# A change to a kernel

A Trainium2 kernel in raw Bass. Each change is traced through the code before it is run; then its result is given, and at the end why.

## The inputs

From the reference program:

~~~python
kernel_name = 'mk_gnn_resnorm_d2_gnn_r32_6c0a6a'
~~~

The reference program's inputs, by name, type and shape:

~~~text
x: float32 [3125, 128]
src: int32 [50000]
dst: int32 [50000]
edge_weight: float32 [50000]
L0_gnn_W_msg: float32 [128, 128]
L0_gnn_b_msg: float32 [128]
L0_gnn_W_ih: float32 [384, 128]
L0_gnn_W_hh: float32 [384, 128]
L0_gnn_b_ih: float32 [384]
L0_gnn_b_hh: float32 [384]
L1_gnn_We0: float32 [256, 128]
L1_gnn_be0: float32 [128]
L1_gnn_Wn0: float32 [256, 128]
L1_gnn_bn0: float32 [128]
L1_gnn_We1: float32 [384, 128]
L1_gnn_be1: float32 [128]
L1_gnn_Wn1: float32 [256, 128]
L1_gnn_bn1: float32 [128]
L1_gnn_We2: float32 [384, 128]
L1_gnn_be2: float32 [128]
L1_gnn_Wn2: float32 [256, 128]
L1_gnn_bn2: float32 [128]
~~~

## The kernel

This version passes the check below. Parts that the changes do not touch are left out, as marked.

~~~python
from contextlib import ExitStack
import concourse.bass as bass
from concourse import mybir
F32 = mybir.dt.float32
BF16 = mybir.dt.bfloat16
F16 = mybir.dt.float16
I32 = mybir.dt.int32
U8 = mybir.dt.uint8
U32 = mybir.dt.uint32
ALU = mybir.AluOpType
ACT = mybir.ActivationFunctionType
AXIS_X = mybir.AxisListType.X
P = 128
NODES = 3125
EDGES = 50000
D = 128
GRU_STEPS = 5
EPS = 1e-5
WINDOWS = -(-NODES // P)
PADDED = WINDOWS * P
LAST = NODES - (WINDOWS - 1) * P
TILES = -(-EDGES // P)
TCH = 4
SPANS = 8
SPAN = -(-NODES // SPANS)
SPAN_COLS = -(-SPAN // 4) * 4
BAND = P // SPANS
BANDS = -(-NODES // BAND)
BAND_STEPS = EDGES // P + BANDS
HOT_BATCH = 8
BAND_ROOM = -(-BAND_STEPS // HOT_BATCH) * HOT_BATCH
SPAN_MUL, SPAN_SHIFT = 1341, 19
QUAD = 4
QUADS = -(-(EDGES // P + WINDOWS) // QUAD)
STEPS = QUADS * QUAD
SORT_STEPS = 128
SORT_QUADS = 43
SORT_TILES = SORT_QUADS * QUAD
REST_STEPS = STEPS - SORT_STEPS
REST_QUADS = REST_STEPS // QUAD
SLOTS = SORT_QUADS + REST_QUADS
TRIPLES = REST_QUADS // 2
EXTRA_EVERY = TRIPLES // (SORT_QUADS - TRIPLES)
ALL_TILES = 759
ROW_SLOTS = 4
X_EARLY = 5
RECORD = 5
HOT_CHUNKS = (0, 8, 24, 48, REST_QUADS)
CHUNK = 512
CHUNKS = -(-NODES // CHUNK)
NO_NODE = 4095
class Marks:
    def __init__(self, sem, base=0):
        self.sem, self.base, self.n = sem, base, 0
    def on(self, ins):
        self.n += 1
        ins.then_inc(self.sem, 1)
        return self.base + self.n
def build(nc, x, xT, src, dst, edge_weight, W_msgT, b_msg, W_ihT, W_hhT, b_ih, b_hh,
          We0, be0, Wn0, bn0, We1, be1, Wn1, bn1, We2, be2, Wn2, bn2, out, debug=None):
    ctx = ExitStack()
    with ctx:
        psum = ctx.enter_context(nc.psum_tensor("psum", [P, 8, CHUNK], F32))
        def sb(name, shape, dt):
            return ctx.enter_context(nc.sbuf_tensor(name, shape, dt))
        keep = {
            "ident": sb("ident", [P, P], F32),
            "ones": sb("ones", [P, P], F32),
            "lane_f": sb("lane_f", [P, 1], F32),
            "col_f": sb("col_f", [P, P], F32),
            "list_i": sb("list_i", [1, SORT_QUADS, 4 * QUAD], I32),
            "over_i": sb("over_i", [1, 1], I32),
            "record_of": sb("record_of", [P, SORT_STEPS, RECORD], F32),
        }
        keep["sorted_in"] = keep["record_of"][:].rearrange("p s f -> p (s f)")[:, 0:SORT_TILES * 3].rearrange(
            "p (j f) -> p j f", f=3)
        keep["placed"] = ctx.enter_context(nc.semaphore("placed"))
        keep["sorted_got"] = ctx.enter_context(nc.semaphore("sorted_got"))
        hT = sb("hT", [P, PADDED], F32)
        dst_rows = nc.dram_tensor("dst_rows", (STEPS * P,), BF16, kind="Internal").ap()
        records = nc.dram_tensor("records", ((ALL_TILES + SORT_STEPS) * P, RECORD), F32, kind="Internal").ap()
        keep["records"] = records
        tables = [nc.dram_tensor(f"{name}_table", (P, STEPS), dt, kind="Internal").ap()
                  for name, dt in (("src", I32), ("dst", F32), ("weight", F32))]
        with ExitStack() as l0:
            def l0_sb(name, shape, dt):
                return l0.enter_context(nc.sbuf_tensor(name, shape, dt))
            keep["place_i"] = l0_sb("place_i", [P, SORT_STEPS], I32)
            keep["band_i"] = l0_sb("band_i", [1, BAND_ROOM], I32)
            keep["band_end"] = l0_sb("band_end", [1, BANDS], I32)
# ... lines 91 to 112 left out
        keep["hot_in"] = [ctx.enter_context(nc.semaphore(f"hot_in{i}")) for i in range(len(HOT_CHUNKS) - 1)]
        keep["w_ab"] = sb("w_ab", [P, 2 * D], F32)
        keep["b_rep_e"] = sb("b_rep_e", [P, D], F32)
        keep["first_in"] = ctx.enter_context(nc.semaphore("first_in"))
# ... lines 117 to 122 left out
def clear_semaphores(nc):
    used = sorted(int(n) for n in nc.released_uncleared_semaphores)
    with nc.Block() as block:
        @block.sync
        def _(sp):
            start = 0
            for i in range(1, len(used) + 1):
                if i == len(used) or used[i] != used[i - 1] + 1:
                    sp.sem_clear(range(used[start], used[i - 1] + 1))
                    start = i
def step_tables(nc, src, dst, edge_weight, l0_inputs, psum, keep, hT, params, dst_rows, tables):
    xT, W_msgT, b_msg, W_ihT, W_hhT, b_ih, b_hh = l0_inputs
    with ExitStack() as ctx:
        def sb(name, shape, dt):
            return ctx.enter_context(nc.sbuf_tensor(name, shape, dt))
        def sem(name):
            return ctx.enter_context(nc.semaphore(name))
        W = WINDOWS
# ... lines 141 to 149 left out
        H_PARTS = 3
# ... lines 151 to 156 left out
        HALF = BANDS // 2
        OTHERS = W - 1
# ... lines 159 to 177 left out
        S, T = SORT_STEPS, SORT_TILES
# ... lines 179 to 203 left out
        SORT_BANK, CHAINED = 7, 4
# ... lines 205 to 226 left out
        def over_banks(bank, n):
            return psum[:, bank:bank + 2, :].rearrange("p b c -> p (b c)")[:, 0:n]
# ... lines 229 to 247 left out
        def largest(v, to, of):
            return v.on(nc.vector.tensor_reduce(to, of, AXIS_X, ALU.max, apply_absolute_value=True))
        def largest_of_h(v, i):
            a, b = (c * NODES // H_PARTS for c in (i, i + 1))
            largest(v, h_parts[:, i:i + 1], hT[:, a:b])
# ... lines 253 to 333 left out
        def _(dve):
            v = Marks(vec)
            def after(ins):
                dve.wait_ge(vec, v.on(ins))
# ... lines 338 to 393 left out
            v.on(nc.vector.tensor_copy(band_of[:], over_banks(1, BAND_ROOM)))
            v.on(nc.vector.tensor_scalar(keep["ident"][:], keep["col_f"][:], keep["lane_f"][:, 0:1],
                                         None, ALU.is_equal))
            done["ident"] = v.n
            dve.wait_ge(picked, 1)
            dve.wait_ge(vec, v.n)
# ... lines 400 to 414 left out
            for i, by in enumerate((4.0, 1.0)):
                v.on(nc.vector.tensor_scalar(row_of[:, i, :], keep["ident"][0:W, 0:W], by, None, ALU.mult))
            dve.wait_ge(iotas, 4)
            v.on(nc.vector.tensor_copy(blocks_h[:], keep["span_h"][:, 1:1 + W].unsqueeze(2).broadcast_to([P, W, 2])))
# ... lines 419 to 459 left out
        def _(pe):
            ones = keep["ones"]
            def over_tiles(out, lhsT, rhs, n=1):
                for q in range(TCH):
                    for i in range(n):
                        mm = nc.tensor.matmul(out, lhsT(q, i), rhs(q), start=(q == 0 and i == 0),
                                              stop=(q == TCH - 1 and i == n - 1))
                return mm
            pe.wait_ge(vec, done["full"])
# ... lines 469 to 501 left out
            for q in range(TCH):
                n = min(P, STEPS - q * P)
                nc.tensor.transpose(psum[0:n, q, 0:P], dst_e[:, q * P:q * P + n],
                                    keep["ident"][:]).then_inc(turned, 1)
            def below(i):
                a = i * CHAINED
                n = min(CHAINED, W - a)
                return a, n, psum[:, i, 0:n * S]
            chains = -(-W // CHAINED)
            def rank_in_tile(*which):
                for i in which:
                    a, n, o = below(i)
                    nc.tensor.matmul(o, above_h[:], in_block[:, a:a + n, :].rearrange("p k s -> p (k s)"),
                                     start=True, stop=False)
# ... lines 516 to 545 left out
            for i in range(chains):
# ... lines 547 to 549 left out
                for k in range(n):
                    for part in range(2):
                        mm = nc.tensor.matmul(psum[:, i, k * S:(k + 1) * S],
                                              row_of[:, part, a + k:a + k + 1].broadcast_to([W, P]),
                                              base_part[0:W, part, :], start=False,
                                              stop=(k == n - 1 and part == 1))
                mm.then_inc(ranked, 1)
        @block.sync
# ... lines 558 to 590 left out
def build_adjacency(nc, psum, keep, adj):
    with ExitStack() as ctx:
        def sb(name, shape, dt):
            return ctx.enter_context(nc.sbuf_tensor(name, shape, dt))
        def sem(name):
            return ctx.enter_context(nc.semaphore(name))
        MOVES, BATCHES, STAGES, BANKS, AT_ONCE, PE_AT_ONCE, AT_A_TIME = 12, 3, 6, 8, 28, 28, 4
        span_h, key_h, place_f = keep["span_h"], keep["key_h"], keep["place_f"]
        src_hot = sb("src_hot", [P, MOVES, SPAN_COLS], F16)
        SIDE = 2
# ... lines 601 to 614 left out
        def _(pool):
            nc.gpsimd.memset(zeros[:], 0.0).then_inc(zeroed, 1)
            pool.wait_ge(zeroed, 1)
            last = (BANDS - 1) % SPANS * BAND + BAND
            nc.gpsimd.memset(adj[last:P, WINDOWS - 1, :], 0.0).then_inc(zeroed, 1)
# ... lines 620 to 681 left out
        def _(sp):
            for g in range(BANDS):
                a = g % SPANS * BAND
                sp.wait_ge(staged, g + 1)
                sp.dma_start(adj[a:a + BAND, g // SPANS, :].rearrange("d (a b) -> d a b", a=SPANS),
                             stage[:, g % STAGES, :]).then_inc(laid[g % STAGES], 16)
            for i in range(STAGES):
                sp.wait_ge(laid[i], 16 * len(range(i, BANDS, STAGES)))
            sp.wait_ge(zeroed, 2)
def chunk_width(c):
    return min(CHUNK, NODES - c * CHUNK)
def group_tiles(g):
    return range(4 * g, min(4 * g + 4, WINDOWS))
def gated_steps(nc, psum, keep, hT, params, adj):
    with ExitStack() as ctx:
        def sb(name, shape, dt):
            return ctx.enter_context(nc.sbuf_tensor(name, shape, dt))
        def sem(name):
            return ctx.enter_context(nc.semaphore(name))
# ... lines 701 to 726 left out
        M_BANKS, AGG_BANK = (0, 1, 2), 3
        R_BANK, Z_BANK, IN_BANK, HN_BANK = 4, 5, 6, 7
        AHEAD = len(M_BANKS)
        EARLY = 5
        listing = sem("listing")
        EXPONENT, TOP, TWICE = 0x7F800000, float((127 + 127 + 14) << 23), float((127 + 127) << 23)
# ... lines 733 to 735 left out
        def _(pool):
            first = keep["list_f"].rearrange("p (i m) f -> p i m f", m=QUAD)
            blocks, windows = (keep["list_i"][:, :, h * QUAD:(h + 1) * QUAD] for h in range(2))
            for s in range(SORT_STEPS):
                nc.gpsimd.indirect_dma_start(
                    out=keep["records"],
                    out_offset=bass.IndirectOffsetOnAxis(ap=keep["place_i"][:, s:s + 1].bitcast(U32), axis=0),
                    in_=keep["record_of"][:, s, :], in_offset=None).then_inc(keep["placed"], 16)
            pool.wait_ge(keep["sorted_got"], 32)
            nc.gpsimd.tensor_copy(blocks, first[:, :, :, 0]).then_inc(listing, 1)
            nc.gpsimd.tensor_copy(windows, first[:, :, :, 1]).then_inc(listing, 1)
            pool.wait_ge(listing, 2)
        @block.sync
        def _(sp):
            sp.wait_ge(keep["placed"], 16 * SORT_STEPS)
            with nc.allow_non_contiguous_dma(reason="a lane's record of every tile"):
                sp.dma_start(keep["sorted_in"][:],
                             keep["records"][0:SORT_TILES * P, 0:3].rearrange("(j p) f -> p j f", p=P)
                             ).then_inc(keep["sorted_got"], 16)
                sp.dma_start(keep["list_f"],
                             keep["records"][0:SORT_TILES * P, 3:5].rearrange("(j p) f -> p j f", p=P)[0:1, :, :]
                             ).then_inc(keep["sorted_got"], 16)
        @block.vector
        def _(dve):
            m = Marks(setup)
            def after(ins):
                dve.wait_ge(setup, m.on(ins))
# ... lines 763 to 765 left out
            after(nc.vector.tensor_reduce(of_all[:], psum[0:3, R_BANK, 0:P], AXIS_X, ALU.max))
            at["spread3"] = m.on(nc.vector.tensor_scalar(spread3[:], keep["ident"][0:3, 0:3], of_all[:, 0:1],
                                                         None, ALU.mult))
            dve.wait_ge(limit, 2)
# ... lines 770 to 782 left out
            def scale(s, g):
                k = len(group_tiles(g))
                dve.wait_ge(messages, s * CHUNKS + g + 1)
                nc.vector.scalar_tensor_tensor(
                    out=scaled_m[:, g % 2, 0:k * P].rearrange("p (t d) -> p t d", d=P),
                    in0=psum[:, M_BANKS[g % AHEAD], 0:k * P].rearrange("p (t d) -> p t d", d=P),
                    scalar=scales[:, 0:1], in1=b_rep[:].unsqueeze(1).broadcast_to([P, k, D]),
                    op0=ALU.mult, op1=ALU.add).then_inc(scaled, 1)
            def split(s, g):
                k = len(group_tiles(g))
                dve.wait_ge(high, s * CHUNKS + g + 1)
                nc.vector.tensor_tensor(parts[:, 4 * g:4 * g + k, 1, :],
                                        scaled_m[:, g % 2, 0:k * P].rearrange("p (t d) -> p t d", d=P),
                                        parts[:, 4 * g:4 * g + k, 0, :], ALU.subtract).then_inc(low, 1)
            def split_groups(s, groups):
                if groups[0] or not isinstance(s, int):
                    dve.wait_ge(low, s * CHUNKS + groups[0])
                scale(s, groups[0])
                for g in groups[1:]:
                    if g >= 2:
                        dve.wait_ge(low, s * CHUNKS + g - 1)
                    scale(s, g)
                    split(s, g - 1)
                split(s, groups[-1])
# ... lines 807 to 827 left out
            def step(s, last):
                first = s * CHUNKS
                split_groups(s, range(EARLY, CHUNKS))
                with dve.Fori(0, CHUNKS - 2) as c:
                    gate(first + c + 1, bass.ds(c * CHUNK, CHUNK), CHUNK)
                if not last:
                    split_groups(s + 1, range(AHEAD))
                c = CHUNKS - 1
                gate(first + c, slice((c - 1) * CHUNK, c * CHUNK), CHUNK)
                if not last:
                    split_groups(s + 1, range(AHEAD, EARLY))
                gate(first + c + 1, slice(c * CHUNK, NODES), chunk_width(c))
# ... lines 840 to 844 left out
        def _(pe):
            def make_messages(s, g):
                pe.wait_ge(h_new, s * CHUNKS + g + 1)
                if g >= AHEAD:
                    pe.wait_ge(scaled, s * CHUNKS + g - AHEAD + 1)
                for i, t in enumerate(group_tiles(g)):
                    mm = nc.tensor.matmul(psum[:, M_BANKS[g % AHEAD], i * P:(i + 1) * P],
                                          hT[:, t * P:(t + 1) * P], w_msg[:], start=True, stop=True)
                mm.then_inc(messages, 1)
            def sum_over(cols, n_cols, windows):
                for w in windows:
                    for part in range(2):
                        mm = nc.tensor.matmul(psum[:, AGG_BANK, 0:n_cols], parts[:, w, part, :],
                                              adj[:, w, cols], start=(w == 0 and part == 0),
                                              stop=(w == WINDOWS - 1 and part == 1))
                return mm
            def sum_chunk(at, cols, n_cols):
                pe.wait_ge(agg_out, at - 1)
                sum_over(cols, n_cols, range(WINDOWS)).then_inc(summed, 1)
            def gate_products(at, slot, cols, n_cols):
                pe.wait_ge(h_new, at + CHUNKS - 1)
                for bank, g, alone in ((R_BANK, 0, False), (Z_BANK, 1, False), (HN_BANK, 2, True)):
                    nc.tensor.matmul(psum[:, bank, 0:n_cols], w_hh[:, g * D:(g + 1) * D], hT[:, cols],
                                     start=True, stop=alone)
                pe.wait_ge(agg_out, at)
                for bank, g, alone in ((R_BANK, 0, False), (Z_BANK, 1, False), (IN_BANK, 2, True)):
                    mm = nc.tensor.matmul(psum[:, bank, 0:n_cols], w_ih[:, g * D:(g + 1) * D],
                                          agg[:, slot, 0:n_cols], start=alone, stop=True)
                mm.then_inc(gates, 1)
            nc.tensor.transpose(psum[0:3, R_BANK, 0:P], params["largest"][:], keep["ident"][:]).then_inc(limit, 1)
            make_messages(0, 0)
            pe.wait_ge(setup, at["spread3"])
            nc.tensor.matmul(psum[:, Z_BANK, 0:3], keep["ones"][0:3, :], spread3[:],
                             start=True, stop=True).then_inc(limit, 1)
            def sum_groups(s, groups, to_make):
                for g in groups:
                    pe.wait_ge(low, s * CHUNKS + g + 1)
                    mm = sum_over(slice(0, CHUNK), CHUNK, group_tiles(g))
                    if g + AHEAD in to_make:
                        make_messages(s, g + AHEAD)
                return mm
            def start_step(s, first=0):
                for g in range(first, AHEAD):
                    make_messages(s, g)
            def step(s, last):
# ... lines 890 to 896 left out
                for c in range(CHUNKS - 2, CHUNKS):
                    sum_chunk(first + c + 1, slice(c * CHUNK, c * CHUNK + chunk_width(c)), chunk_width(c))
                    if c + 1 == CHUNKS and not last:
                        start_step(s + 1)
                    gate_products(first + c, (c - 1) % 2, slice((c - 1) * CHUNK, c * CHUNK), CHUNK)
# ... lines 902 to 912 left out
            def split(s, g):
                k = len(group_tiles(g))
                act.wait_ge(scaled, s * CHUNKS + g + 1)
                nc.scalar.activation(parts[:, 4 * g:4 * g + k, 0, :],
                                     scaled_m[:, g % 2, 0:k * P].rearrange("p (t d) -> p t d", d=P),
                                     ACT.Copy).then_inc(high, 1)
            def take_sum(at, slot, n_cols):
                act.wait_ge(summed, at)
                nc.scalar.activation(agg[:, slot, 0:n_cols], psum[:, AGG_BANK, 0:n_cols],
                                     ACT.Copy, scale=scales[:, 1:2]).then_inc(agg_out, 1)
            def gate(at, n_cols):
                act.wait_ge(gates, at)
                act.wait_ge(h_new, at + CHUNKS - 1)
                nc.scalar.activation(r[:, 0:n_cols], psum[:, R_BANK, 0:n_cols], ACT.Sigmoid,
                                     bias=b_rz[:, 0:1]).then_inc(r_on, 1)
                nc.scalar.activation(z[:, 0:n_cols], psum[:, Z_BANK, 0:n_cols], ACT.Sigmoid,
                                     bias=b_rz[:, 1:2]).then_inc(z_on, 1)
                act.wait_ge(n_pre, at)
                nc.scalar.activation(n[:, 0:n_cols], n[:, 0:n_cols], ACT.Tanh,
                                     bias=b_i[:, 2:3]).then_inc(n_on, 1)
# ... lines 933 to 960 left out
def load_hot(engine, hot_all, hot_in, dst_rows, i):
    a, b = HOT_CHUNKS[i] * QUAD * P, HOT_CHUNKS[i + 1] * QUAD * P
    skip = SORT_STEPS * P
    engine.dma_start(hot_all[:, a:b], dst_rows[skip + a:skip + b].rearrange("(a n) -> a n", a=1)
                     .broadcast_to([P, b - a])).then_inc(hot_in[i], 16)
def add_and_norm(nc, tag, v, base, result, psum, keep, hT, dst_rows=None, first_loads=()):
    with ExitStack() as ctx:
        def sb(name, shape, dt):
            return ctx.enter_context(nc.sbuf_tensor(name + tag, shape, dt))
        def sem(name):
            return ctx.enter_context(nc.semaphore(name + tag))
        BATCHES = (range(0, 1), range(1, 3), range(3, 5), range(5, 7))
# ... lines 973 to 988 left out
        def tiles(batch):
            return range(group_tiles(batch[0])[0], group_tiles(batch[-1])[-1] + 1)
        def halves(batch):
            half = -(-len(tiles(batch)) // 2)
            return tiles(batch)[0:half], tiles(batch)[half:]
        def scaled_by(tile):
            on_dve, on_act = ([t for batch in BATCHES for t in halves(batch)[i] if t <= tile] for i in range(2))
            return len(on_dve), len(on_act)
        def parts(dram, batch):
            a, b = tiles(batch)[0], tiles(batch)[-1] + 1
            whole = min(b, full)
            yield v[:, a:whole, :], dram[a * P:whole * P, :].rearrange("(t p) d -> p t d", p=P)
            if b > full:
                yield v[0:LAST, full, :], dram[full * P:NODES, :]
# ... lines 1003 to 1024 left out
        def _(pe):
            for g in range(CHUNKS):
                for i, t in enumerate(group_tiles(g)):
                    mm = nc.tensor.transpose(psum[:, g, i * P:(i + 1) * P], hT[:, t * P:(t + 1) * P],
                                             keep["ident"][:])
                mm.then_inc(turned, 1)
            if result is None:
                for g in range(CHUNKS):
# ... lines 1033 to 1035 left out
                    for i, t in enumerate(group_tiles(g)):
                        mm = nc.tensor.transpose(psum[:, g, i * P:(i + 1) * P], v[:, t, :],
                                                 keep["ident"][:])
                    mm.then_inc(back, 1)
        @block.vector
# ... lines 1041 to 1072 left out
        def _(act):
            nc.scalar.preload_act_table(ACT.Sqrt)
            for b, batch in enumerate(BATCHES):
                ts = slice(tiles(batch)[0], tiles(batch)[-1] + 1)
                act.wait_ge(vec, at[b])
                nc.scalar.activation(spread[:, ts], spread[:, ts], ACT.Sqrt).then_inc(rooted, 1)
                if b == 0 and dst_rows is not None:
                    for i in range(len(HOT_CHUNKS) - 2):
                        load_hot(nc.scalar, keep["hot_all"], keep["hot_in"], dst_rows, i)
# ... lines 1082 to 1093 left out
def edge_layers(nc, weights, psum, keep, hT, dst_rows, tables, debug):
    with ExitStack() as ctx:
        def sb(name, shape, dt):
            return ctx.enter_context(nc.sbuf_tensor(name, shape, dt))
# ... lines 1098 to 1104 left out
            "rows": sb("rows", [P, ROW_SLOTS, QUAD * P], F32),
        }
        t["dst_rows"] = dst_rows
        t["rows_in"] = [ctx.enter_context(nc.semaphore(f"rows{j}")) for j in range(ROW_SLOTS)]
        t["over_row_in"] = [ctx.enter_context(nc.semaphore(f"over_row_in{i}")) for i in range(len(weights))]
        t["sorted_rows"] = nc.dram_tensor("sorted_rows", (SORT_TILES, 2, P), U8, kind="Internal").ap()
# ... lines 1111 to 1114 left out
        p_dram = nc.dram_tensor("p_dram", (NODES, D), F32, kind="Internal").ap()
        e_dram = [nc.dram_tensor(f"e{i}_dram", (SLOTS, P, QUAD * P), F32, kind="Internal").ap()
                  for i in range(2)]
        over_dram = [nc.dram_tensor(f"over{i}_dram", (ALL_TILES - SORT_TILES, P, P), F32, kind="Internal").ap()
# ... lines 1119 to 1136 left out
            def _(pe):
                node.tensor(pe)
            @block.scalar
            def _(act):
                node.scalar(act)
def weight_loads(t, update, products):
    loads = []
    if update is not None:
        Wn, bn = update
        loads += [(t["w_n"][:], Wn.rearrange("(h p) d -> p h d", p=P)),
                  (t["b_n"][:], bn.rearrange("(p a) -> p a", a=1))]
    if products is not None:
        We, be = products
        loads += [(t["w_ab"][:, 0:D], We[0:D, :]), (t["w_ab"][:, D:2 * D], We[D:2 * D, :]),
                  (t["b_rep_e"][:], be.rearrange("(a n) -> a n", a=1).broadcast_to([P, D]))]
    return loads
def gather_rows(nc, rows, t, p_dram, b, m):
    s = b * QUAD + m
    nc.gpsimd.indirect_dma_start(
        out=rows[:, b % ROW_SLOTS, m * D:(m + 1) * D], out_offset=None, in_=p_dram,
        in_offset=bass.IndirectOffsetOnAxis(ap=t["src_i"][:, s:s + 1].bitcast(U32), axis=0),
    ).then_inc(t["rows_in"][b % ROW_SLOTS], 16)
class NodeStage:
    def __init__(self, ctx, nc, tag, update, products, psum, hT, t, p_dram, tables=None, keep=None):
        def sb(name, shape, dt):
            return ctx.enter_context(nc.sbuf_tensor(name + tag, shape, dt))
        def sem(name):
            return ctx.enter_context(nc.semaphore(name + tag))
        RESIDUES = 2
# ... lines 1166 to 1183 left out
        BANKS, TURN_BANK = 8, 7
        STORES = ((0, 2), (2, 4), (4, 6))
        def p_bank(g):
            return (g - 1) % BANKS if update else g
        def q_bank(g):
            return (g - 2) % BANKS if update else g
        def tiles(g):
            a = 4 * g
            return a, len(group_tiles(g))
        def sums(bank, k):
            return psum[:, bank, 0:k * D].rearrange("p (k d) -> p k d", d=D)
# ... lines 1195 to 1212 left out
        def gpsimd(pool):
            if products and update:
                pool.wait_ge(updated, CHUNKS)
            if products:
                nc.gpsimd.memset(t["agg_t"][:], 0.0).then_inc(made, 1)
                if tables is not None:
                    pool.wait_ge(tabs, 48)
                pool.wait_ge(stored, 16 * (len(STORES) + 1))
        def tensor(pe):
            def new_x(c):
                n = chunk_width(c)
                o = psum[:, c, 0:n]
                if c >= X_EARLY:
                    nc.tensor.matmul(o, t["w_n"][:, 0, :], hT[:, c * CHUNK:c * CHUNK + n],
                                     start=True, stop=False)
                nc.tensor.matmul(o, t["w_n"][:, 1, :], t["agg_t"][:, c * CHUNK:c * CHUNK + n],
                                 start=False, stop=True).then_inc(updated, 1)
            def product(bank, g, half):
                for k, w in enumerate(group_tiles(g)):
                    mm = nc.tensor.matmul(psum[:, bank, k * D:(k + 1) * D], hT[:, w * P:(w + 1) * P],
                                          t["w_ab"][:, half * D:(half + 1) * D], start=True, stop=True)
                return mm
# ... lines 1235 to 1239 left out
            for g in groups:
                if update:
                    pe.wait_ge(x_on, g + 1)
                product(p_bank(g), g, 0).then_inc(p_made, 1)
                if update and g + X_EARLY < CHUNKS:
                    new_x(g + X_EARLY)
            if tables is not None:
                pe.wait_ge(keep["sorted_got"], 32)
                for b, (a, n) in enumerate(((0, P), (P, SORT_TILES - P))):
                    for f in range(2):
                        mm = nc.tensor.transpose(psum[0:n, TURN_BANK, (2 * b + f) * P:(2 * b + f + 1) * P],
                                                 keep["sorted_in"][:, a:a + n, f], keep["ident"][:])
                mm.then_inc(turned, 1)
            for g in groups:
# ... lines 1254 to 1259 left out
            def second_part(g):
                a, k = tiles(g)
                act.wait_ge(resid, g + 1)
                nc.scalar.activation(q_parts[:, a:a + k, 1, :], residue[:, g % RESIDUES, 0:k, :],
                                     ACT.Copy).then_inc(mid, 1)
# ... lines 1265 to 1279 left out
            def third_part(g):
                a, k = tiles(g)
                dve.wait_ge(mid, g + 1)
                nc.vector.tensor_tensor(q_parts[:, a:a + k, 2, :], residue[:, g % RESIDUES, 0:k, :],
                                        q_parts[:, a:a + k, 1, :], ALU.subtract).then_inc(low, 1)
# ... lines 1285 to 1314 left out
def edge_pass(nc, tag, nth, Wc, psum, keep, hT, t, is_first, p_dram, e_before, e_after, over_before,
              over_after, next_loads, node):
    with ExitStack() as ctx:
        def sb(name, shape, dt):
            return ctx.enter_context(nc.sbuf_tensor(name + tag, shape, dt))
        def sem(name):
            return ctx.enter_context(nc.semaphore(name + tag))
        WIDE = QUAD * P
        LAG = 2
        ROWS, BEFORE, AFTER, LOADED, PAIRS, OWN = ROW_SLOTS, 3, 3, 2, 2, 2
        w_c = sb("w_c", [P, D], F32)
        rows = t["rows"]
        own = sb("own", [P, OWN, WIDE], F32)
        before = sb("before", [P, BEFORE, WIDE], F32)
        after = sb("after", [P, AFTER, WIDE], F32)
        hot_w = sb("hot_w", [P, LAG + 1, QUAD, P], F32)
        pair_rows = sb("pair_rows", [P, LOADED, 2 * WIDE], U8)
        pair_src = sb("pair_src", [P, PAIRS, QUAD, P], F32)
# ... lines 1333 to 1354 left out
        e_on = sem("e_on")
        e_turned = sem("e_turned")
        after_on = sem("after_on")
        summed = sem("summed_e")
        agg_on = sem("agg_on")
# ... lines 1360 to 1374 left out
        E_BANKS, T_BANKS, A_BANKS = (0, 1, 2), (3, 4), (5, 6, 7)
        order = []
        for k in range(TRIPLES):
            order += [("sorted", k), ("rest", 2 * k), ("rest", 2 * k + 1)]
            if k % EXTRA_EVERY == EXTRA_EVERY - 1 and k // EXTRA_EVERY < SORT_QUADS - TRIPLES:
                order.append(("sorted", TRIPLES + k // EXTRA_EVERY))
        rest_slots = [q for q in range(SLOTS) if order[q][0] == "rest"]
        sorted_slots = [q for q in range(SLOTS) if order[q][0] == "sorted"]
        def sorted_of(q):
            return sorted_slots.index(q) if order[q][0] == "sorted" else None
        def tiles_of(i):
            return order[sorted_slots[i]][1]
        def rest_of(q):
            return order[q][1]
        def slot_of(b):
            return rest_slots[b]
        def lists(i, first, engine):
            end = 4 * QUAD if i < TRIPLES else 2 * QUAD
            _, values = nc.values_load_multi_w_load_instructions(
                keep["list_i"][0:1, i, first:end], engines=(engine,), min_val=0, max_val=WINDOWS - 1,
                skip_runtime_bounds_check_because="a window's number is a count of at most all the windows but one")
            return values
        def overflow(engine):
            return nc.values_load(keep["over_i"][0:1, 0:1], engines=(engine,), min_val=0,
                                  max_val=ALL_TILES - SORT_TILES)
        def over_window(engine):
            return nc.values_load(over_win[0:1, 0:1], engines=(engine,), min_val=0, max_val=WINDOWS - 1)
        def window_at(q):
            return 0 if sorted_of(q) is not None else (rest_of(q) % 2 + 1) * QUAD
        def e_of(q):
            i = sorted_of(q)
            return rows[:, rest_of(q) % ROWS, :] if i is None else own[:, i % OWN, :]
        block = ctx.enter_context(nc.Block())
        @block.gpsimd
        def _(pool):
            def further_rows():
                with pool.Fori(0, overflow(mybir.EngineType.Pool)) as i:
                    pool.wait_ge(over_hots_on, i * 4 + 4)
                    pool.sem_inc(over_gathering, 1)
                    nc.gpsimd.indirect_dma_start(
                        out=over_row, out_offset=None, in_=p_dram,
                        in_offset=bass.IndirectOffsetOnAxis(ap=over_src[:].bitcast(U32), axis=0),
                    ).then_inc(over_row_in, 16)
            node.gpsimd(pool)
            further_rows()
            for b in range(REST_QUADS):
                if b >= ROWS:
                    pool.wait_ge(summed, slot_of(b - ROWS) + 1)
                for m in range(QUAD):
                    if b >= ROWS and m == 2:
                        pool.wait_ge(spread, slot_of(b - ROWS) + 4)
                    gather_rows(nc, rows, t, p_dram, b, m)
        @block.sync
        def _(sp):
            def load_pair(i):
                sp.dma_start(pair_rows[:, i % LOADED, :],
                             t["sorted_rows"][tiles_of(i) * QUAD:(tiles_of(i) + 1) * QUAD, :, :].rearrange("(a t) f l -> a (t f l)", a=1)
                             .broadcast_to([P, 2 * WIDE])).then_inc(pair_in[i % LOADED], 16)
            def load_before(q):
                sp.dma_start(before[:, q % BEFORE, :], e_before[q]).then_inc(before_in[q % BEFORE], 16)
            def store_after(q):
                sp.wait_ge(after_on, q + 1)
                sp.dma_start(e_after[q], after[:, q % AFTER, :]).then_inc(stored[q % AFTER], 16)
            sp.dma_start(over_rec[:], keep["records"][SORT_TILES * P:(SORT_TILES + 1) * P, :]).then_inc(over_rec_in, 16)
            if is_first:
# ... lines 1440 to 1466 left out
            for to, dram in next_loads:
                sp.dma_start(to, dram).then_inc(next_in, 16)
            for q in range(SLOTS):
                i = sorted_of(q)
                if i is not None and i + LOADED < SORT_QUADS:
                    sp.wait_ge(pair_on, 2 * (i + 1))
                    load_pair(i + LOADED)
                if e_before is not None and q + BEFORE < SLOTS:
                    sp.wait_ge(spread, q + 1)
                    load_before(q + BEFORE)
                if e_after is not None and q >= LAG:
                    store_after(q - LAG)
            if e_after is not None:
                for q in range(SLOTS - LAG, SLOTS):
                    store_after(q)
            sp.wait_ge(next_in, 16 * len(next_loads))
            if e_after is not None:
                for j in range(AFTER):
                    sp.wait_ge(stored[j], 16 * len(range(j, SLOTS, AFTER)))
        @block.tensor
        def _(pe):
            node.tensor(pe)
            pe.wait_ge(node.q_on, CHUNKS)
            if e_before is not None:
                pe.wait_ge(w_in, 16)
            def products(q, values):
                i, b = sorted_of(q), rest_of(q)
                if q >= len(E_BANKS) and sorted_of(q - len(E_BANKS)) is not None:
                    pe.wait_ge(e_on, q - len(E_BANKS) + 1)
                elif q >= len(E_BANKS):
                    pe.wait_ge(added, rest_of(q - len(E_BANKS)) + 1)
                if i is not None:
                    pe.wait_ge(pair_on, 2 * (i + 1))
                elif is_first:
                    pe.wait_ge(hot_t_on, b + 1)
                if e_before is not None:
                    pe.wait_ge(before_in[q % BEFORE], 16 * (q // BEFORE + 1))
                def sums(m):
                    return psum[:, E_BANKS[q % len(E_BANKS)], m * D:(m + 1) * D]
                if i is not None:
                    for m in range(QUAD):
                        nc.tensor.matmul(sums(m), pair_src[:, i % PAIRS, m, :],
                                         t["p_sb"][:, bass.ds(values[m], 1), :],
                                         start=(m == 0), stop=False, skip_group_check=True)
                for m in range(QUAD):
                    if i is not None:
                        hot, window = pair_dst[:, i % PAIRS, m, :], values[QUAD + m]
                    else:
                        s = (b * QUAD + m) * P
                        hot, window = hot_all[:, s:s + P], values[(b % 2 + 2) * QUAD + m]
                    for part in range(3):
                        mm = nc.tensor.matmul(sums(m), hot, t["q_parts"][:, bass.ds(window, 1), part, :],
                                              start=(i is None and m == 0 and part == 0),
                                              stop=(part == 2 and e_before is None), skip_group_check=True)
                if e_before is not None:
                    for m in range(QUAD):
                        mm = nc.tensor.matmul(sums(m), before[:, q % BEFORE, m * P:(m + 1) * P], w_c[:],
                                              start=False, stop=True, skip_group_check=True)
                mm.then_inc(spread, 1)
            def turn_and_sum(q):
                e = e_of(q)
                pe.wait_ge(e_on, q + 1)
                if e_after is not None:
                    if q >= len(T_BANKS):
                        pe.wait_ge(after_on, q - len(T_BANKS) + 1)
                    for m in range(QUAD):
                        mm = nc.tensor.transpose(psum[:, T_BANKS[q % len(T_BANKS)], m * P:(m + 1) * P],
                                                 e[:, m * D:(m + 1) * D], keep["ident"][:])
                    mm.then_inc(e_turned, 1)
                pe.wait_ge(hot_on, (q + 1) * QUAD)
                if q == len(A_BANKS) - 1:
                    pe.wait_ge(agg_on, 1)
                if q >= len(A_BANKS):
                    pe.wait_ge(agg_on, (q - len(A_BANKS) + 1) * QUAD)
                for m in range(QUAD):
                    mm = nc.tensor.matmul(psum[:, A_BANKS[q % len(A_BANKS)], m * P:(m + 1) * P],
                                          e[:, m * D:(m + 1) * D], hot_w[:, q % (LAG + 1), m, :],
                                          start=True, stop=True)
                mm.then_inc(summed, 1)
            def further_tiles():
                with pe.Fori(0, overflow(mybir.EngineType.PE)) as i:
                    pe.wait_ge(over_hots_on, i * 4 + 4)
                    nc.tensor.transpose(psum[:, T_BANKS[0], 0:P], over_hot, keep["ident"][:]).then_inc(over_turn, 1)
                    window = over_window(mybir.EngineType.PE)
                    if over_before is not None:
                        pe.wait_ge(over_before_in, i * 16 + 16)
                    pe.wait_ge(over_turned_on, i + 1)
                    for part in range(3):
                        mm = nc.tensor.matmul(psum[:, E_BANKS[2], 0:D], over_turned,
                                              t["q_parts"][:, bass.ds(window, 1), part, :],
                                              start=(part == 0), stop=(part == 2 and over_before is None))
                    if over_before is not None:
                        mm = nc.tensor.matmul(psum[:, E_BANKS[2], 0:D], over_in, w_c[:], start=False, stop=True)
                    mm.then_inc(over_spread, 1)
                    pe.wait_ge(over_e_on, i + 1)
                    if over_after is not None:
                        nc.tensor.transpose(psum[:, T_BANKS[1], 0:P], over_row, keep["ident"][:])
                    nc.tensor.matmul(psum[:, A_BANKS[-1], 0:P], over_row, over_hot_w, start=True, stop=True
                                     ).then_inc(over_summed, 1)
            for q in range(SLOTS):
                if sorted_of(q) is not None:
                    values = lists(order[q][1], 0, mybir.EngineType.PE)
                if q == 0:
                    further_tiles()
                products(q, values)
                if q >= LAG:
                    turn_and_sum(q - LAG)
            def early_x(c):
                nc.tensor.matmul(psum[:, c, 0:CHUNK], t["w_n"][:, 0, :], hT[:, c * CHUNK:(c + 1) * CHUNK],
                                 start=True, stop=False)
            pe.wait_ge(next_in, 16 * len(next_loads))
            early_x(E_BANKS[(SLOTS - LAG - 1) % len(E_BANKS)])
            for q in range(SLOTS - LAG, SLOTS):
                turn_and_sum(q)
                early_x(E_BANKS[q % len(E_BANKS)])
            for i, bank in enumerate(T_BANKS):
                if e_after is not None:
                    pe.wait_ge(after_on, SLOTS)
                early_x(bank)
        @block.scalar
        def _(act):
            node.scalar(act)
            nc.scalar.preload_act_table(ACT.Relu)
            if is_first:
                load_hot(nc.scalar, hot_all, t["hot_in"], t["dst_rows"], len(HOT_CHUNKS) - 2)
            def relu(q):
                i = sorted_of(q)
                if i is None:
                    act.wait_ge(added, rest_of(q) + 1)
                    source = e_of(q)
                else:
                    act.wait_ge(spread, q + 1)
                    if i >= OWN:
                        act.wait_ge(summed, sorted_slots[i - OWN] + 1)
                    source = psum[:, E_BANKS[q % len(E_BANKS)], 0:WIDE]
                nc.scalar.activation(e_of(q), source, ACT.Relu).then_inc(e_on, 1)
            def take(q):
                act.wait_ge(e_turned, q + 1)
                if q >= AFTER:
                    act.wait_ge(stored[q % AFTER], 16 * (q // AFTER))
                nc.scalar.activation(after[:, q % AFTER, :], psum[:, T_BANKS[q % len(T_BANKS)], 0:WIDE],
                                     ACT.Copy).then_inc(after_on, 1)
            with act.Fori(0, overflow(mybir.EngineType.Activation)) as i:
                act.wait_ge(over_turn, i + 1)
                nc.scalar.activation(over_turned, psum[:, T_BANKS[0], 0:P], ACT.Copy).then_inc(over_turned_on, 1)
                act.wait_ge(over_added, i + 1)
                nc.scalar.activation(over_row, over_row, ACT.Relu).then_inc(over_e_on, 1)
                if over_after is not None:
                    act.wait_ge(over_summed, i + 1)
                    nc.scalar.activation(over_out, psum[:, T_BANKS[1], 0:P], ACT.Copy).then_inc(over_after_on, 1)
            for q in range(SLOTS):
                relu(q)
                if e_after is not None and q >= LAG:
                    take(q - LAG)
            if e_after is not None:
                for q in range(SLOTS - LAG, SLOTS):
                    take(q)
        @block.vector
        def _(dve):
            def turned_hot(b):
                if b in HOT_CHUNKS:
                    dve.wait_ge(t["hot_in"][HOT_CHUNKS.index(b)], 16)
                hot = hot_all[:, b * WIDE:(b + 1) * WIDE]
                nc.vector.tensor_scalar(hot, hot, keep["lane_f"][:, 0:1], None, ALU.is_equal
                                        ).then_inc(hot_t_on, 1)
            def paired_hot(i):
                dve.wait_ge(pair_in[i % LOADED], 16 * (i // LOADED + 1))
                if i >= PAIRS:
                    dve.wait_ge(spread, sorted_slots[i - PAIRS] + 1)
                for f, hot in enumerate((pair_src, pair_dst)):
                    row = pair_rows[:, i % LOADED, :].rearrange("p (m f l) -> p m f l", m=QUAD, f=2)[:, :, f, :]
                    nc.vector.tensor_scalar(hot[:, i % PAIRS, :, :], row, keep["lane_f"][:, 0:1], None,
                                            ALU.is_equal).then_inc(pair_on, 1)
            def weighted_hot(q, m):
                i = sorted_of(q)
                if i is None:
                    s = rest_of(q) * QUAD + m
                    of, weight = t["dst_loc"][:, s:s + 1], t["weight"][:, s:s + 1]
                else:
                    of, weight = (keep["sorted_in"][:, tiles_of(i) * QUAD + m, f:f + 1] for f in (1, 2))
                nc.vector.tensor_scalar(hot_w[:, q % (LAG + 1), m, :], keep["col_f"][:], of, weight, ALU.is_equal,
                                        ALU.mult).then_inc(hot_on, 1)
            def add(q):
                b = rest_of(q)
                row = rows[:, b % ROWS, :]
                dve.wait_ge(spread, q + 1)
                earlier = nth * len(range(b % ROWS, REST_QUADS, ROWS))
                dve.wait_ge(rows_in[b % ROWS], 16 * QUAD * (earlier + b // ROWS + 1))
                nc.vector.tensor_tensor(row, psum[:, E_BANKS[q % len(E_BANKS)], 0:WIDE], row,
                                        ALU.add).then_inc(added, 1)
            def gather_up(q, m, window):
                if q or m:
                    dve.wait_ge(agg_on, q * QUAD + m)
                a = t["agg_t"][:, bass.ds(window * P, P)]
                nc.vector.tensor_tensor(a, psum[:, A_BANKS[q % len(A_BANKS)], m * P:(m + 1) * P], a,
                                        ALU.add).then_inc(agg_on, 1)
            def further_hots():
                nc.vector.tensor_copy(over_src[:], over_rec[:, 3:4]).then_inc(over_hots_on, 1)
                nc.vector.tensor_copy(over_win[:], over_rec[0:1, 4:5]).then_inc(over_hots_on, 1)
                nc.vector.tensor_scalar(over_hot, keep["col_f"][:], over_rec[:, 1:2], None,
                                        ALU.is_equal).then_inc(over_hots_on, 1)
                nc.vector.tensor_scalar(over_hot_w, keep["col_f"][:], over_rec[:, 1:2], over_rec[:, 2:3],
                                        ALU.is_equal, ALU.mult).then_inc(over_hots_on, 1)
            dve.wait_ge(over_rec_in, 16)
            further_hots()
            if is_first:
                dve.wait_ge(keep["sorted_got"], 32)
                dve.wait_ge(node.tabs, 48)
            for q in range(LAG + 1):
                for m in range(QUAD):
                    weighted_hot(q, m)
            if not is_first:
                paired_hot(0)
            node.vector(dve)
            if is_first:
                paired_hot(0)
                for b in range(2):
                    turned_hot(b)
            dve.wait_ge(node.made, 1)
            with dve.Fori(0, overflow(mybir.EngineType.DVE)) as i:
                dve.wait_ge(over_hots_on, i * 4 + 4)
                dve.wait_ge(over_row_in, i * 16 + 16)
                dve.wait_ge(over_spread, i + 1)
                nc.vector.tensor_tensor(over_row, psum[:, E_BANKS[2], 0:D], over_row, ALU.add
                                        ).then_inc(over_added, 1)
                window = over_window(mybir.EngineType.DVE)
                dve.wait_ge(over_summed, i + 1)
                a = t["agg_t"][:, bass.ds(window * P, P)]
                nc.vector.tensor_tensor(a, psum[:, A_BANKS[-1], 0:P], a, ALU.add).then_inc(over_agg_on, 1)
                dve.wait_ge(over_agg_on, i + 1)
                dve.wait_ge(over_rec_in, i * 16 + 32)
                further_hots()
            for q in range(SLOTS):
                i = sorted_of(q)
                if i is None:
                    add(q)
                    if is_first and rest_of(q) + 2 < REST_QUADS:
                        turned_hot(rest_of(q) + 2)
                elif i + 1 < SORT_QUADS:
                    paired_hot(i + 1)
                if q >= LAG:
                    k = window_at(q - LAG)
                    if k == 0:
                        values = lists(order[q - LAG][1], QUAD, mybir.EngineType.DVE)
                    dve.wait_ge(summed, q - LAG + 1)
                    for m in range(QUAD):
                        gather_up(q - LAG, m, values[k + m])
                        if q + 1 < SLOTS:
                            weighted_hot(q + 1, m)
            for q in range(SLOTS - LAG, SLOTS):
                k = window_at(q)
                if k == 0:
                    values = lists(order[q][1], QUAD, mybir.EngineType.DVE)
                dve.wait_ge(summed, q + 1)
                for m in range(QUAD):
                    gather_up(q, m, values[k + m])
_INS = ["x", "src", "dst", "edge_weight", "L0_gnn_W_msg", "L0_gnn_b_msg", "L0_gnn_W_ih", "L0_gnn_W_hh",
        "L0_gnn_b_ih", "L0_gnn_b_hh", "L1_gnn_We0", "L1_gnn_be0", "L1_gnn_Wn0", "L1_gnn_bn0",
        "L1_gnn_We1", "L1_gnn_be1", "L1_gnn_Wn1", "L1_gnn_bn1", "L1_gnn_We2", "L1_gnn_be2",
        "L1_gnn_Wn2", "L1_gnn_bn2"]
_TRANSPOSED = ("L0_gnn_W_msg", "L0_gnn_W_ih", "L0_gnn_W_hh")
def kernel(**inputs):
    import numpy as np
    from concourse import bacc
    from concourse.bass_utils import run_bass_kernel_spmd
    nc = bacc.Bacc("TRN2", target_bir_lowering=False, num_devices=1)
    laid = []
    for name in _INS:
        a = np.asarray(inputs[name])
        laid.append((name, np.ascontiguousarray(a.T if name in _TRANSPOSED else a)))
        if name == "x":
            laid.append(("xT", np.ascontiguousarray(a.T)))
    arrays, args = {}, []
    for name, a in laid:
        arrays[f"in_{name}"] = a
        args.append(nc.dram_tensor(f"in_{name}", a.shape, mybir.dt.from_np(a.dtype),
                                   kind="ExternalInput").ap())
    out = nc.dram_tensor("out", (NODES, D), F32, kind="ExternalOutput").ap()
    build(nc, *args, out)
    results = run_bass_kernel_spmd(nc, [arrays], core_ids=[0])
    return results.results[0]["out"]
~~~

## The check

Each version is built for the chip and then run in the instruction-level simulator with its race detector on. The run must end, and the outputs must be finite and agree with the reference within bounds. A version can fail by a data race, a semaphore race, a deadlock, NaN or inf, wrong values, a read of memory that it has not written, or a refusal by the build. The simulator fills memory that was never written with NaN and refuses most reads of bytes that still belong to an earlier tile.

## Change 1, to the kernel above

~~~diff
--- before.py
+++ after.py
@@ -34,7 +34,7 @@
 QUADS = -(-(EDGES // P + WINDOWS) // QUAD)
 STEPS = QUADS * QUAD
 SORT_STEPS = 128
-SORT_QUADS = 43
+SORT_QUADS = 44
 SORT_TILES = SORT_QUADS * QUAD
 REST_STEPS = STEPS - SORT_STEPS
 REST_QUADS = REST_STEPS // QUAD
@@ -1526,13 +1526,6 @@
             def turn_and_sum(q):
                 e = e_of(q)
                 pe.wait_ge(e_on, q + 1)
-                if e_after is not None:
-                    if q >= len(T_BANKS):
-                        pe.wait_ge(after_on, q - len(T_BANKS) + 1)
-                    for m in range(QUAD):
-                        mm = nc.tensor.transpose(psum[:, T_BANKS[q % len(T_BANKS)], m * P:(m + 1) * P],
-                                                 e[:, m * D:(m + 1) * D], keep["ident"][:])
-                    mm.then_inc(e_turned, 1)
                 pe.wait_ge(hot_on, (q + 1) * QUAD)
                 if q == len(A_BANKS) - 1:
                     pe.wait_ge(agg_on, 1)
@@ -1543,6 +1536,13 @@
                                           e[:, m * D:(m + 1) * D], hot_w[:, q % (LAG + 1), m, :],
                                           start=True, stop=True)
                 mm.then_inc(summed, 1)
+                if e_after is not None:
+                    if q >= len(T_BANKS):
+                        pe.wait_ge(after_on, q - len(T_BANKS) + 1)
+                    for m in range(QUAD):
+                        mm = nc.tensor.transpose(psum[:, T_BANKS[q % len(T_BANKS)], m * P:(m + 1) * P],
+                                                 e[:, m * D:(m + 1) * D], keep["ident"][:])
+                    mm.then_inc(e_turned, 1)
             def further_tiles():
                 with pe.Fori(0, overflow(mybir.EngineType.PE)) as i:
                     pe.wait_ge(over_hots_on, i * 4 + 4)
~~~

### Trace

1. Inventory.
 - Hunk 1: `SORT_QUADS` goes 43 to 44. This moves `SORT_TILES`, `SLOTS`, `EXTRA_EVERY`, the shapes of `list_i`, `sorted_in`, `sorted_rows`, `over_dram`, and the slot order.
 - Hunk 2: in `turn_and_sum` the transposes into T_BANKS, with their `after_on` wait and `e_turned` increment, leave the front.
 - Hunk 3: the same lines return after `mm.then_inc(summed, 1)`. The buffers are `rows`, `own`, PSUM banks 3, 4 and 5 to 7; the semaphores are `summed`, `e_turned`, `after_on`.

2. Constants. WINDOWS = 25, EDGES//P = 390, QUADS = 104, STEPS = 416, REST_STEPS = 288, REST_QUADS = 72, TRIPLES = 36. SORT_TILES becomes 176. EXTRA_EVERY = 36 // 8 = 4 (was 36 // 7 = 5). Extras are appended at k = 3, 7, ..., 31, eight in number; k = 35 gives 8, which is not below 8. The order holds 36 + 8 = 44 sorted and 72 rest entries, so SLOTS = 116. The count agrees.

3. Do the shapes still fit? `sorted_in` takes 176*3 = 528 of 128*5 = 640 floats. The node transposes take `(P, SORT_TILES - P)`, that is 48 columns, into four 128-wide strips of bank 7. `list_i` grows by 64 bytes. The sort's own use of T and the `list_f` allocation lie in left-out lines, so nothing is claimed there.

4. Does `values` stay right with the new extras? An extra follows both rests of its triple, and `lists(order[q][1], ...)` reloads at the next sorted slot. A rest slot therefore still uses its own triple's list. For i >= 36, `end = 2 * QUAD` suffices. Closed.

5. The tail: `early_x(E_BANKS[(SLOTS - LAG - 1) % 3])` is bank 113 % 3 = 2, then 114 gives 0 and 115 gives 1. All three banks are served once, after `e_on` of their slots. T_BANKS still wait on `after_on, SLOTS`. Closed.

6. Could the move deadlock? Transposes of q wait for `after_on` q-1, which is take(q-2), needing `e_turned` of q-2, issued earlier. The sums wait for `agg_on` from slot q-3. DVE needs only `summed`, now sooner. No cycle.

7. Now `summed` no longer implies that the transposes have read `e`. Its waiters that reuse `e` are `relu` for `own` and the gathers for `rows`.

8. `own`: `relu(q)` waits for `summed` of `sorted_slots[i - OWN]`. Does a transpose still read that buffer? ACT ran `take(q-3)` before `relu(q)`, and take waits `e_turned, q-2`, covering slots up to q-3. Sorted slots begin 0, 3, 6, 9, 12, 13, 16; two apart in i, the smallest distance is 4 (9 to 13, 12 to 16). ScalarE is strict FIFO per the Trainium skill's PSUM page, and the earlier wait was met. Closed.

9. `rows`: for b >= 4 the pool does `pool.wait_ge(summed, slot_of(b - ROWS) + 1)` and then gathers m = 0 and m = 1 into columns 0 to 255 of `rows[:, b % 4]`. Take b = 4: slot_of(0) = 1, wait `summed` >= 2. On PE, `turn_and_sum(1)` raises `summed` to 2 and only then transposes `e[:, m * D:(m + 1) * D]`, from that same `rows` slot 0. Nothing tells the pool that those reads ended.

10. Does the `spread` wait close it? It stands at `m == 2`: `spread` >= slot_of(0)+4 = 5, i.e. products(4), issued after turn_and_sum(1). Matmuls complete in program order by the Trainium skill's PSUM page, so m = 2, 3 are safe. For m = 0, 1 it comes too late.

11. Does an earlier pool wait help? For b = 5: slot_of(1) = 2, and the wait left by b = 4 was `spread` >= 5, products(4). PE runs products(4) before turn_and_sum(2), so the transposes of slot 2 follow it. In the middle, b = 40: slot_of(36) = 59 (18 triples, four extras, offset 1), and b = 39 left slot_of(35)+4 = 57+4 = 61, products(60), while turn_and_sum(59) follows products(61). For b = 71 slot_of(67) = 109, and b = 70 left 108+4 = 112, products(111), before turn_and_sum(109). Unclosed at each of these trips.

12. It applies whenever `e_after` is not None; the `e{i}_dram` buffers exist for two passes, though the calls are left out.

13. Weighing: the constant change traces clean where printed, and banks and `own` are closed. The gathers of m = 0, 1 write `rows` with no order against the moved transposes' reads. The race detector is expected to report this as a data race on SBUF, on any schedule. A wrong value would only be a consequence.

Verdict before the run: it fails with a data race (chance of passing: 4 in 100).

### Result

The version failed with a data race.

~~~text
RaceCondition: Single-core race (core 0)
WRITE(rows) without proper synchronization with prior op READ(rows) which is PE instruction #3019, but this WRITE is only synchronized with PE instructions through #3018. The current op is SDMA packets on SWDGE queue 0 (qPoolDynamic) engines 0,1,2,3,4,5,6,7,8,9,10,11,12,13,14,15 (#145 on engine 0).
Prior Instruction I-15649 :  PE Matmult out=[dt.float32@psum_set+2048:[[4096, 128], [1, 128]]] in=[dt.float32@ident_set:[[128, 128], [1, 128]], dt.float32@rows_set:[[2048, 128], [1, 128]]] start_tensor_calc=True stop_tensor_calc=True is_transpose=True tile_size=(128, 128) tile_position=(0, 0) 
Current Instruction I-13704 :  PL DMACopy out=[dt.float32@rows_set:[[2048, 128], [1, 128]]] in=[dt.float32@p_dram_set:[[128, 3125], [1, 128]], dt.uint32@src_i_set+16:[[288, 128], [1, 1]], R[Pool_last_index_13702]] queue=qPoolDynamic mode=Copy oob_is_err=True cce_op=AluOpType.bypass single_packet=False ant_dge_precooked=False  update:S[rows0]+=16
~~~

## Trying a fix

Step 9 found this. `src_i_set+16` is s = 16, so b = 4, m = 0; `psum_set+2048` is bank 4, the slot 1 transpose, #3019; `summed` reaches only #3018. The pool must wait for `e_turned` wherever transposes exist. `summed` serves otherwise.

~~~diff
--- before.py
+++ after.py
@@ -1420,5 +1420,5 @@
             for b in range(REST_QUADS):
                 if b >= ROWS:
-                    pool.wait_ge(summed, slot_of(b - ROWS) + 1)
+                    pool.wait_ge(summed if e_after is None else e_turned, slot_of(b - ROWS) + 1)
                 for m in range(QUAD):
                     if b >= ROWS and m == 2:
~~~

`e_turned` is raised by the last transpose of a slot, after its sums in PE order, so its count covers both reads of `rows`. The wait adds no cycle: those transposes need only earlier `after_on` counts, as before the change. `own` stays covered by `take`. Left over is a second fault behind this early race, from the 44 sorted quads in later slots or in left-out lines; the printed counts agree. Chance of passing: 88 in 100.

The patched version passed the check.

The run confirms that `e_turned` in the pool's wait closes the reported race with sums first and `SORT_QUADS` at 44; no chip run was made. It cures the fault: the m = 0 and 1 gathers can no longer overlap that slot's transposes, and that missing order was the race. The forecast's "need only earlier `after_on` counts" is false: they also need `e_on` and now follow the `hot_on` and `agg_on` waits, still without a cycle.

## Why change 1 failed

A wait releases a buffer by itself only if every read of it is ordered before the increments that the wait counts; a read by another engine that is not needs another wait, as `take` gives for `own`, or a barrier. Before the change the pool's wait on `summed` met this, because the sums were the last PE reads of a `rows` slot and, by the Trainium skill's PSUM page, matmuls complete in program order.

A chip could be harmed too: the failing version has no wait between the gather's DMA and the PE read, so wrong edge values could reach `e_after`. Not run.

The trace in hindsight. The trace's forecast was right, and steps 9 and 10 decided it. Recounted, the slots 59, 57, 109 and 108 of step 11 and the 116 slots hold.

Step 6 is false in "DVE needs only `summed`": `gather_up` also waits on `agg_on`, and `add` on `spread` and `rows_in`; the order still has no cycle.

Step 3 left the sort's hidden lines open; the patched version keeps 44, which settles that doubt for this check. Step 12's pass calls are in left-out lines, but the reported transpose shows that such a pass exists.

To carry over. When reads of a reused buffer are moved behind the instruction that raises its release semaphore, list every waiter on that semaphore and check each part of the refill separately: here a later `spread` wait saved m = 2 and 3 but not m = 0 and 1.
